# A change to a kernel

A Trainium2 kernel in raw Bass. Each change is traced through the code before it is run; then its result is given, and at the end why.

## The inputs

From the reference program:

~~~python
kernel_name = 'mk_seq_postln_d1_jaxref_r4_b46bf4'
~~~

The reference program's inputs, by name, type and shape:

~~~text
L0_attn_x: float32 [2, 2048, 256]
L0_attn_w_qkv: float32 [768, 256]
L0_attn_w_o: float32 [256, 256]
L0_attn_ln1_g: float32 [256]
L0_attn_ln1_b: float32 [256]
L0_attn_ln2_g: float32 [256]
L0_attn_ln2_b: float32 [256]
L0_attn_mlp_w1: float32 [1024, 256]
L0_attn_mlp_b1: float32 [1024]
L0_attn_mlp_w2: float32 [256, 1024]
L0_attn_mlp_b2: float32 [256]
L0_ffn_wqkv: float32 [2, 256, 1536]
L0_ffn_q_scale: float32 [2, 64]
L0_ffn_k_scale: float32 [2, 64]
L0_ffn_wo: float32 [2, 512, 256]
L0_ffn_ln_g: float32 [2, 256]
L0_ffn_ln_b: float32 [2, 256]
L0_ffn_w1: float32 [2, 256, 1364]
L0_ffn_b1: float32 [2, 1364]
L0_ffn_w2: float32 [2, 682, 256]
L0_ffn_b2: float32 [2, 256]
~~~

## The kernel

This version passes the check below. Parts that the changes do not touch are left out, as marked.

~~~python
from contextlib import ExitStack
import concourse.bass as bass
import numpy as np
from concourse import mybir
F32 = mybir.dt.float32
F32R = mybir.dt.float32r
I32 = mybir.dt.int32
ALU = mybir.AluOpType
ACT = mybir.ActivationFunctionType
AX = mybir.AxisListType
P = 128
B, SEQ, D = 2, 2048, 256
TOK = B * SEQ
NCH = TOK // P
U = 4
ITERS = NCH // U
KD = D // P
# ... lines 18 to 26 left out
class Attention:
    def __init__(self, heads, dim, rows, row_step):
# ... lines 29 to 37 left out
        self.WCOLS = KD * self.QKV + self.KO * D
# ... lines 39 to 43 left out
class Mlp:
    def __init__(self, hidden, gated, turns, z_banks, first_z_banks, early):
# ... lines 46 to 55 left out
        self.WCOLS = KD * self.IN + self.NF * D
MLP_A = Mlp(4 * D, False, (0, 4, 5, 6, 7, 3), (1, 2), (0, 1), 4)
MLP_B = Mlp(int(D * 4 * 2 / 3), True, (0, 2, 6, 7, 1, 3), (4, 5), (0, 2), 2)
WA = max(ATT_A.WCOLS, ATT_B.WCOLS)
WM = max(MLP_A.WCOLS, MLP_B.WCOLS)
A_FIRST, A_LAST = -4, NCH + 2
def a_chunk(n):
    return 0 <= n < NCH
# ... lines 64 to 66 left out
    before, now = (n - 1) % 3, n % 3
# ... lines 68 to 84 left out
def build(nc, io):
# ... lines 86 to 90 left out
    with ctx:
# ... lines 92 to 95 left out
        psum = ctx.enter_context(nc.psum_tensor("psum", [P, 8, 512], F32))
        bank = [psum[:, i, :] for i in range(8)]
        work = bank[0:3]
        scores = bank[3:5]
        probs_t = bank[5:7]
        heads_out = bank[7]
# ... lines 102 to 121 left out
        g_h32 = sbuf("g_h32", [P, KD, GT])
        g_h_hi, g_h_lo = sbuf("g_h_hi", [P, KD, GT], F32R), sbuf("g_h_lo", [P, KD, GT], F32R)
# ... lines 124 to 176 left out
        wm_raw = sbuf("wm_raw", [P, MLP_A.WCOLS], at=a_ctx)
# ... lines 178 to 201 left out
        SA = sems("a", """load0 load1 load2 load3 res0 res1 store0 store1 params phase_set
            ln_step ln_rstd z_ready xt_ready h32_ready h_hi h_lo
            projected v_copied qk_twice stack_t kt_hi kt_lo qt_rounded qt_ready
            scores_ready max_ready exp_ready pt_ready pt_copied select_ready pv_done head_copied
            out_steps o_ready o_hi o_lo y_ready""")
        SB = sems("b", """load0 load1 load2 load3 res0 res1 store0 store1 params
# ... lines 208 to 210 left out
            inv_ready inv_wide inv_spread r_copied o_scaled o_hi o_lo wo_ready y_ready""")
        mlp_names = """load0 load1 old0 old1 store out_store params stats aggr var rstd z_ready xt_ready h32_ready h_hi h_lo h_lo_pool
            in_ready gate_ready hid_ready u_hi u_lo_dve u_lo_pool y_ready y_added res_ready
            f_sum f_stats f_var f_rstd fin_ready"""
        MA = sems("ma", " ".join(n for n in mlp_names.split() if n not in ("hid_ready", "u_lo_pool", "out_store")))
        MB = sems("mb", mlp_names)
        def mlp_behind(layer):
            return (MLP_A, MA) if layer == 0 else (MLP_B, MB)
# ... lines 219 to 228 left out
        def sp_attention_a(sp):
# ... lines 230 to 235 left out
            def store(n):
                sp.wait_ge(S["y_ready"], n + 1)
# ... lines 238 to 253 left out
            for s in range(A_FIRST, A_LAST):
# ... lines 255 to 261 left out
                if s == 2 * U + 8:
                    for i in range(2):
                        sp.wait_ge(S[f"store{i}"], 16 + 16 * U)
                    sp_mlp(sp, MLP_A, MA, None, opening=True)
            for i in range(2):
                sp.wait_ge(S[f"store{i}"], 16 + 16 * (NCH // 2))
        def sp_attention(sp, layer, opening=False):
# ... lines 269 to 278 left out
            def store(n):
                sp.wait_ge(S["y_ready"], g0 + n + 1)
# ... lines 281 to 316 left out
        def sp_mlp(sp, c, S, layer, opening=False):
            def token_rows(ap, start, cols=slice(0, D), n=GT):
                return ap[start:start + n, cols].rearrange("(c p) d -> p c d", p=P)
            def load_old(t_local, slot):
                sp.dma_start(g_old[slot][:], token_rows(io["x"] if c is MLP_A else x_state, t_local * GT)).then_inc(
                    S[f"old{slot}"], 16)
            def load(t_local, slot):
                s = S[f"load{slot}"]
                halves = [g_in[slot][:, :, i, :] for i in range(3)]
                if c is MLP_A:
# ... lines 327 to 337 left out
            def store(t_local, t):
                sp.wait_ge(S["fin_ready"], t + 1)
                if c is MLP_A:
# ... lines 341 to 345 left out
            if opening == "last":
# ... lines 347 to 351 left out
                at = SEQ if c is MLP_A else (layer + 1) * (TOK + P) + SEQ
                sp.dma_start(x_state_sh[at:at + 1, :], zero_row[0:1, 1, :]).then_inc(zero_rows_stored, 16)
                return
            if opening:
# ... lines 356 to 359 left out
                if c is MLP_A:
# ... lines 361 to 390 left out
                sp.wait_ge(S["store"], base * n + n * NGRP)
                return
            else:
                for half in range(2):
                    sp.wait_ge(S["fin_ready"], base + NGRP + half)
                    sp.dma_start(token_rows(io["out"], (NGRP - 1) * GT + half * 2 * P, n=2 * P),
                                 g_fin[:, 2 * half:2 * half + 2, :]).then_inc(S["out_store"], 16)
            sp.wait_ge(S["out_store"], base * 16 + 16 * NGRP + 32)
        @block.sync
        def _(sp):
            for e in range(2):
                sp.sem_inc(SA[f"store{e}"], 16)
                sp.sem_inc(SB[f"store{e}"], 32)
            sp.sem_inc(MA["store"], 32)
            sp.sem_inc(MB["store"], 32)
            sp.sem_inc(MB["out_store"], 16)
            sp_attention_a(sp)
            sp.wait_ge(first_zero_stored, 16 * (LAYERS + 2))
            sp_mlp(sp, MLP_A, MA, None)
            for layer in range(LAYERS):
                sp_attention(sp, layer)
# ... lines 412 to 418 stand in the diff
            return nc.tensor.matmul(out, a_lo, b_hi, start=False, stop=last)
        def pe_attention_a(pe):
            c, S = ATT_A, SA
            W0, W1, W2, O = bank[0], bank[1], bank[2], bank[3]
            wqkv_hi = wa_hi[:, 0:KD * c.QKV].rearrange("p (k n) -> p k n", k=KD)
            wqkv_lo = wa_lo[:, 0:KD * c.QKV].rearrange("p (k n) -> p k n", k=KD)
            wo_hi = wa_hi[:, KD * c.QKV:c.WCOLS].rearrange("p (k n) -> p k n", k=c.KO)
            wo_lo = wa_lo[:, KD * c.QKV:c.WCOLS].rearrange("p (k n) -> p k n", k=c.KO)
            def transpose_z(m):
                pe.wait_ge(S["z_ready"], m + 1)
                if m > 0:
                    pe.wait_ge(S["h32_ready"], m)
                if a_chunk(m - 2):
                    pe.wait_ge(S["qt_ready"], m - 1)
                if a_chunk(m - 4):
                    pe.wait_ge(S["o_ready"], 2 * (m - 4) + 2)
                for k in range(KD):
                    mm = nc.tensor.transpose(W1[:, k * P:k * P + P], z[:, k * P:k * P + P], ident[:])
                mm.then_inc(S["xt_ready"], 1)
            def project(out, c0, w):
                for k in range(KD):
                    mm = product3(out[:, 0:w], h_hi[:, k * P:k * P + P], h_lo[:, k * P:k * P + P],
                                  wqkv_hi[:, k, c0:c0 + w], wqkv_lo[:, k, c0:c0 + w], k == 0, k == KD - 1)
                return mm
            def project_qk(n):
# ... lines 444 to 447 left out
                if n > 0:
                    pe.wait_ge(S["kt_lo"], n)
                project(W0, 0, 512).then_inc(S["projected"], 1)
            def project_v(n):
                pe.wait_ge(S["h32_ready"], min(n + 2, NCH))
                if n > 0:
                    pe.wait_ge(S["qt_ready"], n)
                if n > 2:
                    pe.wait_ge(S["o_lo"], n - 2)
# ... lines 457 to 468 left out
            def scores(n, p):
                if p == 0:
                    pe.wait_ge(S["kt_lo"], n + 1)
                    pe.wait_ge(S["qt_ready"], n + 1)
# ... lines 473 to 475 left out
                for j in range(2):
                    t = 2 * p + j
                    for part in range(2):
                        for g in range(4):
                            rows = slice(32 * g, 32 * g + 32)
                            out = bank[4 + g][:, j * 256:j * 256 + 256].rearrange("p (a k) -> p a k", a=2)
                            if a_batch_first(n):
                                mm = nc.tensor.matmul(out[:, now, :], q_t[rows, t, n % 2, :], k_t[part][rows, t, n % 3, :],
                                                      start=part == 0, stop=part == 1)
                            else:
                                mm = nc.tensor.matmul(out, q_t[rows, t, n % 2, :], k_t[part][rows, t, pair, :],
                                                      start=part == 0, stop=part == 1)
                mm.then_inc(S["scores_ready"], 2)
            def transpose_probs(i):
                pe.wait_ge(S["exp_ready"], i + 1)
                if i > 0:
                    pe.wait_ge(S["pt_copied"], i)
                for k in range(4):
                    mm = nc.tensor.transpose(W2[:, k * P:k * P + P], a_probs[:, i % 2, k, :], ident[:])
                mm.then_inc(S["pt_ready"], 1)
            def values(n, p):
                if n + p > 0:
                    pe.wait_ge(S["head_copied"], 2 * n + p)
# ... lines 499 to 505 stand in the diff
                    t = 2 * p + j
                    for m, probs_of in blocks:
                        for g in range(4):
                            mm = nc.tensor.matmul(O[32 * g:32 * g + 32, t * P:t * P + P], v_aug[:, m % VRING, 4 * t + g, :],
                                                  probs_of[:, 2 * p + g // 2, 2 * (g % 2) + j, :],
                                                  start=(m == blocks[0][0]), stop=(m == n), tile_position=(0, 32 * g))
                mm.then_inc(S["pv_done"], 1)
            def transpose_heads(n):
                pe.wait_ge(S["head_copied"], 2 * n + 2)
# ... lines 515 to 538 stand in the diff
                                  wo_hi[:, k, :], wo_lo[:, k, :], k == 0, k == KD - 1)
                mm.then_inc(S["out_steps"], 1)
            for s in a_steps():
                if s == NCH:
                    break
                if a_chunk(s):
# ... lines 545 to 552 stand in the diff
                    project_qk(s + 1)
                if a_chunk(s):
                    transpose_probs(4 * s)
                if a_chunk(s - 1):
                    values(s - 1, 1)
                if a_chunk(s):
                    scores(s, 1)
                    transpose_probs(4 * s + 1)
                if a_chunk(s + 1):
# ... lines 562 to 590 stand in the diff
            c, S, g0 = ATT_B, SB, layer * NCH
            W0, W1, W2, O = bank[0], bank[2], bank[1], bank[3]
            mlp, behind = mlp_behind(layer)
            early = [bank[i] for i in mlp.Z]
            wqkv_hi = wa_hi[:, 0:KD * c.QKV].rearrange("p (k n) -> p k n", k=KD)
            wqkv_lo = wa_lo[:, 0:KD * c.QKV].rearrange("p (k n) -> p k n", k=KD)
            wo_hi = wa_hi[:, KD * c.QKV:c.WCOLS].rearrange("p (k n) -> p k n", k=c.KO)
            wo_lo = wa_lo[:, KD * c.QKV:c.WCOLS].rearrange("p (k n) -> p k n", k=c.KO)
            def transpose_x(n):
                pe.wait_ge(S[f"load{n % U}"], b_load_count(layer, n))
                if n == 2:
                    pe.wait_ge(S["v_copied"], g0 + 1)
                    if layer > 0:
                        pe.wait_ge(behind["y_added"], 4 * NGRP * layer - 1)
                if n == 3:
                    pe.wait_ge(S["h_lo"], g0 + 3)
                if n > 3:
                    pe.wait_ge(S["v_copied"], g0 + n - 1)
                    pe.wait_ge(S["r_copied"], g0 + n - 3)
                src = x_in[:, n % U, :, :].rearrange("p a d -> p (a d)")
                out = early[0][:, n * D:n * D + D] if n < 2 else W2
                for k in range(KD):
                    mm = nc.tensor.transpose(out[:, k * P:k * P + P], src[:, k * P:k * P + P], ident[:])
                mm.then_inc(S["xt_ready"], 1)
            def project(n, part, out):
                for k in range(KD):
                    mm = product3(out[:], b_h_hi[:, n % 2, k * P:k * P + P], b_h_lo[:, n % 2, k * P:k * P + P],
                                  wqkv_hi[:, k, part * 512:part * 512 + 512], wqkv_lo[:, k, part * 512:part * 512 + 512],
                                  k == 0, k == KD - 1)
# ... lines 620 to 629 left out
            def project_k(n):
# ... lines 631 to 634 left out
                elif n == 1:
                    pe.wait_ge(S["k_squared"], g0 + 1)
                project(n, 1, W1 if n else early[1])
            def project_v(n):
                if n == 0:
                    pe.wait_ge(S["q_squared"], g0 + 1)
                elif n == 1:
# ... lines 642 to 654 left out
            def scores(n, r):
# ... lines 656 to 662 left out
                if n > 2 and r == 0:
                    pe.wait_ge(S["y_ready"], g0 + n - 2)
                pair, now = a_keys(n)
                at = n % 3 if b_batch_first(n) else pair
                for j in range(2):
                    t = 2 * r + j
                    outs = []
                    for b in range(2):
                        out = bank[4 + 2 * r + b][:, j * 256:j * 256 + 256].rearrange("p (a k) -> p a k", a=2)
# ... lines 672 to 678 left out
            def transpose_probs(n, r):
                i = 2 * (g0 + n) + r
                pe.wait_ge(S["exp_ready"], i + 1)
                if n == NCH - 1 and r == 1:
                    pe.wait_ge(S["y_ready"], g0 + NCH - 2)
                now = a_keys(n)[1]
                for k in range(4):
                    for half in (now,) if b_batch_first(n) else (0, 1):
                        at = (k % 2) * 256 + half * P
                        mm = nc.tensor.transpose(bank[4 + 2 * r + k // 2][:, at:at + P], b_probs[:, r, k, half, :], ident[:])
                mm.then_inc(S["pt_ready"], 1)
            def values(n, r):
                i = 2 * (g0 + n) + r
                pe.wait_ge(S["pt_act"], i + 1)
                pe.wait_ge(S["pt_dve"], i + 1)
                if r == 0:
                    pe.wait_ge(S["v_copied"], g0 + max(n + 1, 2))
                    if n > 0:
                        pe.wait_ge(S["o_scaled"], g0 + n)
                now = a_keys(n)[1]
                blocks = [(n, now)] if b_batch_first(n) else [(n - 1, 1 - now), (n, now)]
                for j in range(2):
                    t = 2 * r + j
                    for m, half in blocks:
                        for b in range(2):
                            rows, h = slice(64 * b, 64 * b + 64), 2 * t + b
                            mm = nc.tensor.matmul(O[rows, t * P:t * P + P], v_tok[m % U][:, h * 64:h * 64 + 64],
                                                  b_pt[:, r, 2 * j + b, half, :], start=(m == blocks[0][0]), stop=(m == n),
                                                  tile_position=(0, 64 * b))
                mm.then_inc(S["pv_done"], 1)
            def spread_inverse(n):
                pe.wait_ge(S["inv_wide"], g0 + n + 1)
                pe.wait_ge(S["v_copied"], g0 + min(n + 3, NCH))
                if n == NCH - 2:
                    pe.wait_ge(S["y_ready"], g0 + NCH - 3)
# ... lines 714 to 718 left out
            def out_project(n):
                if n == NCH - 4:
                    pe.wait_ge(S["r_copied"], g0 + NCH - 2)
                elif n == NCH - 3:
                    pe.wait_ge(S["max_ready"], 2 * (g0 + NCH))
                elif n == NCH - 1:
                    pe.wait_ge(S["pt_dve"], 2 * (g0 + NCH) - 1)
                else:
                    pe.wait_ge(S["pt_act"], 2 * (g0 + min(n + 2, NCH - 1)) + 1)
                pe.wait_ge(S["o_hi"], g0 + n + 1)
                pe.wait_ge(S["o_lo"], g0 + n + 1)
                for k in range(c.KO):
                    mm = product3(bank[b_out(n)][:, 0:D], b_o_hi[:, k * P:k * P + P], b_o_lo[:, k * P:k * P + P],
                                  wo_hi[:, k, :], wo_lo[:, k, :], k == 0, k == c.KO - 1)
                mm.then_inc(S["wo_ready"], 1)
# ... lines 734 to 745 left out
            for s in b_steps():
# ... lines 747 to 749 left out
                if b_chunk(s - 1):
                    values(s - 1, 0)
                    values(s - 1, 1)
                    spread_inverse(s - 1)
                if s == NCH + 1:
                    pe.wait_ge(S["pt_act"], 2 * (g0 + NCH))
                    pe.wait_ge(S["pt_dve"], 2 * (g0 + NCH))
                    pe_mlp(pe, MLP_B, MB, layer, opening=1)
                if s == NCH - 1:
                    out_project(s - 2)
# ... lines 760 to 769 left out
                if s == NCH - 2:
                    out_project(s - 2)
                if b_chunk(s):
                    transpose_probs(s, 1)
                if s == NCH - 1:
                    pe.wait_ge(S["kt_copied"], g0 + NCH)
                    pe.wait_ge(S["qt_copied"], g0 + NCH)
                    pe_mlp(pe, MLP_B, MB, layer, opening="z")
# ... lines 778 to 782 left out
                if b_chunk(s - 2) and s not in (NCH - 2, NCH - 1):
                    out_project(s - 2)
                if s == NCH:
                    pe_mlp(pe, MLP_B, MB, layer, opening=0)
                if b_chunk(s + 2):
                    project_v(s + 2)
            pe.wait_ge(S["y_ready"], g0 + NCH)
        def b_load_count(layer, n):
            return 48 * (layer * (NCH // U) + n // U + 1)
        def hidden_bank(c, f, part=0):
            return bank[c.TURNS[(2 * f + part if c.gated else f) % 6]]
        def z_bank(c, t, k):
            return bank[(c.FIRST_Z if t % NGRP == 0 else c.Z)[k]]
        B_LOWS = [("u_lo_dve", 1), ("u_lo_pool", 1), ("u_lo_dve", 2), ("u_lo_pool", 2), ("u_lo_pool", 3), ("u_lo_dve", 3)]
        def pe_mlp(pe, c, S, layer, opening=None):
            w1_hi = wm_hi[:, 0:KD * c.IN].rearrange("p (k n) -> p k n", k=KD)
            w1_lo = wm_lo[:, 0:KD * c.IN].rearrange("p (k n) -> p k n", k=KD)
            w2_hi = wm_hi[:, KD * c.IN:c.WCOLS].rearrange("p (k n) -> p k n", k=c.NF)
            w2_lo = wm_lo[:, KD * c.IN:c.WCOLS].rearrange("p (k n) -> p k n", k=c.NF)
            y_banks = [[bank[i] for i in c.Y[0:2]], [bank[i] for i in c.Y[2:4]]]
            def transpose_z(t, banks):
                pe.wait_ge(S["z_ready"], t + 1)
                for k in range(KD):
                    for i in range(4):
                        mm = nc.tensor.transpose(bank[banks[k]][:, i * P:i * P + P], g_z[:, i, k * P:k * P + P], ident[:])
                mm.then_inc(S["xt_ready"], 1)
            def hidden(t, f, steady):
# ... lines 810 to 813 left out
                elif per * f in (2, 4) and steady:
# ... lines 815 to 817 left out
                elif c.gated:
# ... lines 819 to 821 left out
                for out, c0, w in targets:
                    for k in range(KD):
                        mm = product3(out[0:w, :], w1_hi[:, k, c0:c0 + w], w1_lo[:, k, c0:c0 + w],
                                      g_h_hi[:, k, :], g_h_lo[:, k, :], k == 0, k == KD - 1)
                    mm.then_inc(S["in_ready"], 1)
            def down(t, half):
# ... lines 828 to 849 left out
                mm.then_inc(S["y_ready"], 1)
# ... lines 851 to 887 left out
        def _(pe):
            pe.wait_ge(consts_loaded, 32)
            pe_attention_a(pe)
            pe_mlp(pe, MLP_A, MA, None)
            for layer in range(LAYERS):
                pe_attention(pe, layer)
                pe_mlp(pe, MLP_B, MB, layer)
# ... lines 895 to 901 left out
        def dve_attention_a(v):
            c, S = ATT_A, SA
            W0, W1, W2 = bank[0], bank[1], bank[2]
# ... lines 905 to 922 left out
            def gain_bias(m):
# ... lines 924 to 930 left out
                for k in range(KD):
                    ins = nc.vector.tensor_scalar(h32[:, k * P:k * P + P], W1[:, k * P:k * P + P],
                                                  vec_a[:, k:k + 1], vec_a[:, 2 + k:3 + k], ALU.mult, ALU.add)
                ins.then_inc(S["h32_ready"], 1)
            def low_k_t(n):
                v.wait_ge(S["kt_hi"], n + 1)
                now = n % 3
                nc.vector.tensor_tensor(k_t[1][:, :, now, :], W0[:].rearrange("p (t q) -> p t q", q=P),
                                        k_t[0][:, :, now, :].bitcast(F32), ALU.subtract).then_inc(S["kt_lo"], 1)
            def finish_q_t(n):
# ... lines 941 to 945 left out
                nc.vector.scalar_tensor_tensor(q_t[:, :, n % 2, :], W1[:].rearrange("p (t q) -> p t q", q=P), row_kind[:, 0:1],
                                               q_rounded[:].bitcast(F32), ALU.mult, ALU.subtract).then_inc(S["qt_ready"], 1)
# ... lines 948 to 951 left out
                if i == 0:
                    v.wait_ge(S["params"], 32)
                    v.wait_ge(consts_set, 1)
                v.wait_ge(S["scores_ready"], i + 1)
                data = big[:].unsqueeze(2).to_broadcast([P, 4, P]) if a_batch_first(n) else s[:, :, 1 - now, :]
                nc.vector.copy_predicated(s[:, :, now, :], picks, data).then_inc(S["max_ready"], 1)
                v.wait_ge(S["max_ready"], 2 * i + 1)
                nc.vector.tensor_reduce(a_neg_max[:, n % 2, r, :], s[:, :, now, :], AX.X, ALU.min).then_inc(S["max_ready"], 1)
            def normalize_heads(n):
                v.wait_ge(S["out_steps"], 3 * n + 1)
                src = W1[:].rearrange("p (h d) -> p h d", d=32)
                nc.vector.reciprocal(a_inv[:], src[:, :, 16]).then_inc(S["o_ready"], 1)
                v.wait_ge(S["o_ready"], 2 * n + 1)
                nc.vector.tensor_tensor(heads(a_o), src[:, :, 0:16], a_inv[:].unsqueeze(2).to_broadcast([P, 16, 16]),
                                        ALU.mult).then_inc(S["o_ready"], 1)
            def split_o(n):
                v.wait_ge(S["o_hi"], n + 1)
                nc.vector.tensor_tensor(a_o_lo, W1[:, D:2 * D], a_o_hi.bitcast(F32), ALU.subtract).then_inc(S["o_lo"], 1)
            def add_residual(n):
                v.wait_ge(S["out_steps"], 3 * n + 3)
                v.wait_ge(S[f"res{n % 2}"], 16 * (n // 2 + 1))
# ... lines 973 to 982 stand in the diff
                if a_chunk(s + 2):
                    gain_bias(s + 2)
# ... lines 985 to 992 stand in the diff
                    dve_mlp(v, MLP_A, MA, None, opening=1)
                if a_chunk(s + 4):
# ... lines 995 to 1010 stand in the diff
            def heads(ap):
                return ap.rearrange("p (h d) -> p h d", d=c.DH)
            def h_low(n):
                v.wait_ge(S["h_hi"], g0 + n + 1)
                nc.vector.tensor_tensor(b_h_lo[:, n % 2, :], W2[:, 0:D], b_h_hi[:, n % 2, :].bitcast(F32),
                                        ALU.subtract).then_inc(S["h_lo"], 1)
            def norms(n, i):
                v.wait_ge(S[["q_squared", "k_squared"][i]], g0 + n + 1)
                nc.vector.tensor_reduce(norm2[:, 8 * i:8 * i + 8], heads(squares[i][:, n % 2, :]), AX.X,
                                        ALU.add).then_inc(S["norm2_part"], 1)
                if i == 0:
                    v.wait_ge(S["norm2_part"], 2 * (g0 + n) + 2)
                    if g0 + n > 0:
                        v.wait_ge(S["rnorm_ready"], g0 + n)
                    nc.vector.tensor_scalar_max(norm2c[:], norm2[:], 1e-24).then_inc(S["norm2_ready"], 1)
            def rotate_q(n):
                v.wait_ge(S["rope_ready"], g0 + n + 1)
                rotate(nc.vector, 0, n, S["q_parts"])
                v.wait_ge(S["q_parts"], 4 * (g0 + n) + 3)
                nc.vector.tensor_tensor(cos_part[0][:], cos_part[0][:], squares[0][:, n % 2, :], ALU.add).then_inc(S["q_parts"], 1)
            def rotate_first_k():
# ... lines 1032 to 1053 left out
            def maxima(n, r):
# ... lines 1055 to 1062 left out
                for k in range(4):
                    out = masked[:, r, k, :, :].rearrange("p a q -> p (a q)")
                    src = bank[4 + 2 * r + k % 2][:, (k // 2) * 256:(k // 2) * 256 + 256]
# ... lines 1066 to 1079 left out
            def scale_o(n):
                v.wait_ge(S["r_copied"], g0 + n + 1)
                v.wait_ge(S["pv_done"], 2 * (g0 + n) + 2)
                if g0 + n > 0:
                    v.wait_ge(S["o_lo"], g0 + n)
                nc.vector.tensor_tensor(b_o[:], O[:], b_inv_t[:], ALU.mult).then_inc(S["o_scaled"], 1)
            def add_residual(n):
                v.wait_ge(S["wo_ready"], g0 + n + 1)
                v.wait_ge(S[f"res{n % 2}"], 16 * ((g0 + n) // 2 + 1))
                v.wait_ge(S[f"store{n % 2}"], 32 + 32 * ((g0 + n) // 2))
                nc.vector.tensor_tensor(y_out[:, n % 2, :], bank[b_out(n)][:, 0:D], x_res[:, n % 2, :], ALU.add).then_inc(S["y_ready"], 1)
            if opening == 1:
                v.wait_ge(S["h_hi"], g0 + 2)
                nc.vector.tensor_tensor(b_h_lo[:].rearrange("p n d -> p (n d)"), bank[mlp_behind(layer)[0].Z[0]][:],
# ... lines 1094 to 1106 left out
            if opening == 4:
                if layer == 0:
                    v.wait_ge(MA["f_sum"], NGRP)
# ... lines 1110 to 1112 left out
            for s in b_steps():
# ... lines 1114 to 1116 left out
                if s == NCH - 1:
                    dve_mlp(v, MLP_B, MB, layer, opening=0)
                    add_residual(s - 2)
                if b_chunk(s + 1) and s + 1 > 0:
                    rotate_q(s + 1)
                if s == 0:
                    scale_rotated(s + 1)
                    h_low(s + 3)
                    dve_mlp(v, *mlp_behind(layer), None if layer == 0 else layer - 1, opening="finish")
                if b_chunk(s - 1):
                    scale_o(s - 1)
                if s == NCH - 1:
                    dve_mlp(v, MLP_B, MB, layer, opening=1)
# ... lines 1130 to 1134 left out
                if s == NCH - 2:
                    add_residual(s - 2)
# ... lines 1137 to 1144 left out
                if s == NCH - 1:
                    dve_mlp(v, MLP_B, MB, layer, opening=2)
                    dve_mlp(v, MLP_B, MB, layer, opening=3)
# ... lines 1148 to 1152 left out
                if s == -1:
                    h_low(2)
                    dve_mlp(v, *mlp_behind(layer), None if layer == 0 else layer - 1, opening="finish_stats")
                if b_chunk(s - 2) and s not in (NCH - 2, NCH - 1):
                    add_residual(s - 2)
        def b_copy_probs(copy, n, r, pair):
            src = bank[4 + 2 * r + pair].rearrange("p (k a q) -> p k a q", k=2, a=2)
# ... lines 1160 to 1174 left out
        def m_load_count(c, t, slot):
            per = 16 if c is MLP_A else 48
            return (t - slot) * (per // 2) + per
        def dve_mlp(v, c, S, layer, opening=None):
            vec = vec_a if c is MLP_A else vec_b
            g0c = 4 if c is MLP_A else 0
# ... lines 1181 to 1199 left out
            def gain_bias(t):
                v.wait_ge(S["xt_ready"], t + 1)
                for k in range(KD):
                    nc.vector.tensor_scalar(g_h32[:, k, :], z_bank(c, t, k)[:], vec[:, g0c + k:g0c + k + 1],
                                            vec[:, g0c + 2 + k:g0c + 3 + k], ALU.mult, ALU.add).then_inc(S["h32_ready"], 1)
# ... lines 1205 to 1228 left out
            def add_product(t, slot, half):
# ... lines 1230 to 1233 left out
                v.wait_ge(S["y_ready"], t * 2 + (half + 1))
                for i in range(2 * half, 2 * half + 2):
                    y = bank[c.Y[i]]
# ... lines 1237 to 1254 left out
            def finish(t, slot, at=slice(0, 4), more=0):
                if at.start == 0:
                    if c is MLP_A:
# ... lines 1258 to 1331 left out
        def _(v):
# ... lines 1333 to 1336 left out
            dve_mlp(v, MLP_A, MA, None)
            for layer in range(LAYERS):
                dve_attention(v, layer)
                dve_mlp(v, MLP_B, MB, layer)
# ... lines 1341 to 1344 left out
        def act_attention_a(a):
            c, S = ATT_A, SA
            W0, W1, W2, O = bank[0], bank[1], bank[2], bank[3]
            def h_high(m):
                a.wait_ge(S["h32_ready"], m + 1)
# ... lines 1350 to 1373 left out
            def round_q_t(n):
# ... lines 1375 to 1377 left out
                else:
                    a.wait_ge(S["qt_ready"], n)
                nc.scalar.activation(q_rounded[:].rearrange("p t q -> p (t q)"), W1[:], ACT.Copy,
                                     scale=row_kind[:, 1:2]).then_inc(S["qt_rounded"], 1)
            def exponentials(i):
# ... lines 1383 to 1386 left out
                now = a_keys(n)[1]
                for k in range(4):
                    b, j = k // 2, k % 2
                    at = j * 256 + now * P
                    ins = nc.scalar.activation(a_probs[:, i % 2, k, :], bank[4 + 2 * (i % 2) + b][:, at:at + P], ACT.Exp,
                                               bias=a_neg_max[:, n % 2, r, k:k + 1], scale=-1.0)
                ins.then_inc(S["exp_ready"], 1)
            def copy_probs(i):
                n, r = a_round(i)
                a.wait_ge(S["pt_ready"], i + 1)
                if n > 0:
                    a.wait_ge(S["pv_done"], 2 * (n - 1) + r // 2 + 1)
                nc.scalar.activation(p_now[:, r, :, :].rearrange("p h q -> p (h q)"), W2[:], ACT.Copy).then_inc(S["pt_copied"], 1)
            def copy_heads(n, p):
                a.wait_ge(S["pv_done"], 2 * n + p + 1)
                if n > 0:
                    a.wait_ge(S["out_steps"], 3 * n - 2)
                at = slice(p * D, p * D + D)
                nc.scalar.activation(head_t[:, at], O[:, at], ACT.Copy).then_inc(S["head_copied"], 1)
            def o_high(n):
                a.wait_ge(S["out_steps"], 3 * n + 2)
                a.wait_ge(S["xt_ready"], min(n + 5, NCH))
# ... lines 1409 to 1417 stand in the diff
                if a_chunk(s + 1):
                    copy_twice(s + 1, 1)
                if a_chunk(s):
                    exponentials(4 * s + 1)
# ... lines 1422 to 1427 stand in the diff
                    copy_probs(4 * s + 1)
                if a_chunk(s + 1):
                    copy_v(s + 1)
                if a_chunk(s):
                    exponentials(4 * s + 2)
# ... lines 1433 to 1438 stand in the diff
                if a_chunk(s + 2):
                    h_high(s + 2)
                if s + 2 == 0:
                    for k in range(SPLIT):
# ... lines 1443 to 1450 stand in the diff
            early = [bank[i] for i in mlp_behind(layer)[0].Z]
            def h_high(n):
                a.wait_ge(S["xt_ready"], g0 + n + 1)
                a.wait_ge(S["projected"], 3 * g0 + b_projected(n - 2, 2))
                nc.scalar.activation(b_h_hi[:, n % 2, :], W2[:, 0:D], ACT.Copy).then_inc(S["h_hi"], 1)
            def copy_qk(n, i):
                parts, squared = (("q_parts", "q_squared"), ("k_parts", "k_squared"))[i]
                a.wait_ge(S["projected"], 3 * g0 + b_projected(n, i))
                if g0 + n >= 2:
                    a.wait_ge(S[parts], 4 * (g0 + n - 1))
                src = (W0, W1)[i] if n else early[i]
                nc.scalar.activation(qk[i][:, n % 2, :], src[:], ACT.Copy)
                nc.scalar.activation(squares[i][:, n % 2, :], src[:], ACT.Square).then_inc(S[squared], 1)
            def copy_v(n):
                a.wait_ge(S["projected"], 3 * g0 + b_projected(n, 2))
                if n >= U:
                    a.wait_ge(S["pv_done"], 2 * (g0 + n - U + 1) + 2)
                nc.scalar.activation(v_tok[n % U][:], (early[0], bank[3], W2)[min(n, 2)][:], ACT.Copy).then_inc(S["v_copied"], 1)
            def k_t_high(n):
                a.wait_ge(S["qk_t"], 2 * (g0 + n) + 1)
                if n >= 3:
# ... lines 1472 to 1502 left out
            def o_high(n):
                a.wait_ge(S["o_scaled"], g0 + n + 1)
                if g0 + n > 0:
                    a.wait_ge(S["wo_ready"], g0 + n)
                nc.scalar.activation(b_o_hi[:], b_o[:], ACT.Copy).then_inc(S["o_hi"], 1)
# ... lines 1508 to 1511 left out
            if opening == 2:
                if layer == 0:
                    a.wait_ge(MA["fin_ready"], NGRP - 1)
# ... lines 1515 to 1522 left out
            for s in b_steps():
# ... lines 1524 to 1547 left out
                if b_chunk(s - 1):
                    o_high(s - 1)
                if s == NCH - 1:
                    act_mlp(a, MLP_B, MB, layer, opening=True)
# ... lines 1552 to 1555 left out
        def act_mlp(a, c, S, layer, opening=False):
            vec, b0 = (vec_a, 8) if c is MLP_A else (vec_b, 10)
            def h_high(t):
                a.wait_ge(S["h32_ready"], t * KD + KD)
                nc.scalar.activation(g_h_hi[:], g_h32[:], ACT.Copy).then_inc(S["h_hi"], 1)
            def gates(t, f):
                r = c.rows[f]
                if c.gated:
                    a.wait_ge(S["in_ready"], t * (2 * c.NF - 1) + 2 * f + 1)
                    if f >= RING:
                        a.wait_ge(S["hid_ready"], t * c.NF + (f - RING + 1))
                else:
                    a.wait_ge(S["in_ready"], t * c.NF + (f + 1))
                    if f >= RING:
                        a.wait_ge(S["u_lo_dve"], t * c.NF + (f - RING + 1))
                rows = slice(0, P) if r == P else slice(64, 64 + r)
                nc.scalar.activation(gate[f % RING][0:r, :], hidden_bank(c, f)[rows, :], ACT.Gelu,
                                     bias=vec[rows, b0 + f:b0 + f + 1]).then_inc(S["gate_ready"], 1)
            def high(t, f):
                r = c.rows[f]
                src = hid if c.gated else gate
                a.wait_ge(S["hid_ready"] if c.gated else S["gate_ready"], t * c.NF + (f + 1))
                nc.scalar.activation(u_hi[0:r, f, :], src[f % RING][0:r, :], ACT.Copy).then_inc(S["u_hi"], 1)
            def group(t, more, pieces):
                overlap = not more and next_layer(layer) < LAYERS
                if overlap:
                    act_attention(a, next_layer(layer), opening=1)
                gates(t, 0)
                for f in range(c.NF):
                    if f + 1 < c.NF:
                        gates(t, f + 1)
                    high(t, f)
                    if f < len(pieces):
                        split_high(a, w_raw, wa_hi, wa_loaded, wa_hi_done, ATT_B.WCOLS, pieces[f], 1 if layer is None else layer + 2)
                if more:
                    h_high(t + 1)
                if overlap:
                    act_attention(a, next_layer(layer), opening=2)
            base = 0 if layer is None else layer * NGRP
            if opening:
                h_high(base)
                return
            for t in range(NGRP):
                group(base + t, t + 1 < NGRP, wa_pieces(layer, t))
        @block.scalar
        def _(a):
            act_attention_a(a)
            act_mlp(a, MLP_A, MA, None)
            for layer in range(LAYERS):
                act_attention(a, layer)
                act_mlp(a, MLP_B, MB, layer)
        def pool_attention_a(pool):
            S = SA
            def inverse_std(m):
                pool.wait_ge(S["ln_step"], 3 * m + 3)
                if m > 0:
                    pool.wait_ge(S["z_ready"], m)
                nc.gpsimd.tensor_tensor(rstd[:], var_eps[:], minus_half[:, 0:1], ALU.pow).then_inc(S["ln_rstd"], 1)
            def h_low(m):
                pool.wait_ge(S["h_hi"], m + 1)
                nc.gpsimd.tensor_tensor(h_lo, h32[:], h_hi.bitcast(F32), ALU.subtract).then_inc(S["h_lo"], 1)
            def select(i):
                r = i % 4
                pool.wait_ge(S["pt_copied"], i + 1)
                now, before = p_now[:, r, :, :], p_before[:, r, :, :]
                if not a_batch_first(i // 4):
                    nc.gpsimd.affine_select(before, now, [[0, 4], [-1, P]], ALU.is_ge, 0.0, base=-1, channel_multiplier=1)
                nc.gpsimd.affine_select(now, now, [[0, 4], [1, P]], ALU.is_ge, 0.0, base=0, channel_multiplier=-1).then_inc(
                    S["select_ready"], 1)
            nc.gpsimd.memset(v_aug[:].rearrange("p n h d -> p (n h d)"), 1.0).then_inc(S["phase_set"], 1)
            pool.wait_ge(consts_set, 1)
            for s in a_steps():
                if a_chunk(s + 1):
                    h_low(s + 1)
                if a_chunk(s - 1):
                    select(4 * s - 2)
# ... lines 1632 to 1641 stand in the diff
                if s == NCH - 3:
                    pool_mlp(pool, MLP_A, MA, None, opening=0)
            pool.wait_ge(S["y_ready"], NCH)
        def pool_attention(pool, layer, opening=False):
            S, g0 = SB, layer * NCH
            def tables(n):
                pool.wait_ge(S[f"load{n % U}"], b_load_count(layer, n))
                if n == 0:
                    pool.wait_ge(S["params"], 64 + 16 * layer)
                if g0 + n > 0:
                    pool.wait_ge(S["q_parts"], 4 * (g0 + n))
                    pool.wait_ge(S["k_parts"], 4 * (g0 + n))
                nc.gpsimd.tensor_tensor(rope[:].rearrange("p a d -> p (a d)"), rope_in[:, n % U, :],
                                        rope_scale[:].rearrange("p a d -> p (a d)"), ALU.mult).then_inc(S["rope_ready"], 1)
            def rotate_k(n):
                if g0 + n > 0:
                    pool.wait_ge(S["k_rot"], g0 + n)
                pool.wait_ge(S["rope_ready"], g0 + n + 1)
                pool.wait_ge(S["norm2_part"], 2 * (g0 + n) + 1)
                rotate(nc.gpsimd, 1, n, S["k_parts"])
                pool.wait_ge(S["k_parts"], 4 * (g0 + n) + 3)
                nc.gpsimd.tensor_tensor(cos_part[1][:], cos_part[1][:], squares[1][:, n % 2, :], ALU.add).then_inc(S["k_parts"], 1)
# ... lines 1664 to 1668 left out
            def o_low(n):
                pool.wait_ge(S["o_hi"], g0 + n + 1)
                nc.gpsimd.tensor_tensor(b_o_lo[:], b_o[:], b_o_hi[:].bitcast(F32), ALU.subtract).then_inc(S["o_lo"], 1)
# ... lines 1672 to 1705 left out
            pool.wait_ge(S["y_ready"], g0 + NCH)
        def pool_mlp(pool, c, S, layer, opening=None):
# ... lines 1708 to 1714 left out
            def residual(t, slot, steady):
# ... lines 1716 to 1718 left out
                src = g_in[slot][:, :, 0:2, :] if c is MLP_A else g_in[slot][:, :, 0:3:2, :]
# ... lines 1720 to 1731 left out
            def group(t, slot, more, before, steady, pieces):
# ... lines 1733 to 1745 left out
                elif more:
# ... lines 1747 to 1770 left out
        def _(pool):
            pool_attention_a(pool)
            pool_mlp(pool, MLP_A, MA, None)
# ... lines 1774 to 1869 left out
~~~

## The check

Each version is built for the chip and then run in the instruction-level simulator with its race detector on. The run must end, and the outputs must be finite and agree with the reference within bounds. A version can fail by a data race, a semaphore race, a deadlock, NaN or inf, wrong values, a read of memory that it has not written, or a refusal by the build. The simulator fills memory that was never written with NaN and refuses most reads of bytes that still belong to an earlier tile.

## Change 1, to the kernel above

~~~diff
--- before.py
+++ after.py
@@ -412,7 +412,7 @@
                 sp_mlp(sp, MLP_B, MB, layer)
             sp.wait_ge(zero_rows_stored, 32 * LAYERS)
         def a_out(n):
-            return bank[3 if n < NCH - 2 else 2]
+            return bank[3 if n < NCH - 3 else 2]
         def product3(out, a_hi, a_lo, b_hi, b_lo, first, last):
             nc.tensor.matmul(out, a_hi, b_hi, start=first, stop=False)
             nc.tensor.matmul(out, a_hi, b_lo, start=False, stop=False)
@@ -499,7 +499,7 @@
                 if p == 0:
                     pe.wait_ge(S["v_copied"], n + 1)
                     if a_chunk(n - 2):
-                        pe.wait_ge(S["y_ready"], n - 1)
+                        pe.wait_ge(S["y_ready"], min(n - 1, NCH - 3))
                 pe.wait_ge(S["select_ready"], 4 * n + 2 * p + 2)
                 blocks = [(n, p_now)] if a_batch_first(n) else [(n - 1, p_before), (n, p_now)]
                 for j in range(2):
@@ -515,24 +515,24 @@
                 pe.wait_ge(S["qt_ready"], min(n + 3, NCH))
                 if n > 0:
                     pe.wait_ge(S["o_lo"], n)
-                if n == NCH - 2:
-                    pe.wait_ge(MA["h32_ready"], KD)
                 for r in range(4):
                     mm = nc.tensor.transpose(W1[:, r * P:r * P + P], head_t[:, r * P:r * P + P], ident[:])
                 mm.then_inc(S["out_steps"], 1)
             def transpose_o(n):
                 pe.wait_ge(S["o_ready"], 2 * n + 2)
+                if n == NCH - 3:
+                    pe.wait_ge(MA["h32_ready"], KD)
                 for k in range(KD):
                     mm = nc.tensor.transpose(W1[:, D + k * P:D + k * P + P], a_o[:, k * P:k * P + P], ident[:])
                 mm.then_inc(S["out_steps"], 1)
             def out_project(n):
                 pe.wait_ge(S["o_hi"], n + 1)
                 pe.wait_ge(S["o_lo"], n + 1)
-                if n < NCH - 2:
+                if n < NCH - 3:
                     pe.wait_ge(S["head_copied"], 2 * n + 4)
                 else:
                     pe.wait_ge(S["pt_copied"], 4 * NCH)
-                if n == NCH - 1:
+                if n > NCH - 3:
                     pe.wait_ge(S["y_ready"], n)
                 for k in range(KD):
                     mm = product3(a_out(n)[:, 0:D], a_o_hi[:, k * P:k * P + P], a_o_lo[:, k * P:k * P + P],
@@ -545,8 +545,13 @@
                     scores(s, 0)
                 if a_chunk(s - 1):
                     transpose_probs(4 * s - 1)
-                if a_chunk(s - 2):
+                if a_chunk(s - 2) and s < NCH - 1:
                     transpose_o(s - 2)
+                if s == NCH - 1:
+                    pe.wait_ge(S["kt_lo"], NCH)
+                    pe.wait_ge(S["qt_ready"], NCH)
+                    pe.wait_ge(S["o_ready"], 2 * (NCH - 3) + 2)
+                    pe_mlp(pe, MLP_A, MA, None, opening="z")
                 if a_chunk(s + 2):
                     transpose_z(s + 2)
                 if a_chunk(s + 1):
@@ -562,29 +567,29 @@
                     project_v(s + 1)
                     transpose_k(s + 1)
                 if s == NCH - 1:
-                    pe.wait_ge(S["kt_lo"], NCH)
-                    pe.wait_ge(S["qt_ready"], NCH)
-                    pe.wait_ge(S["o_lo"], NCH - 2)
-                    pe_mlp(pe, MLP_A, MA, None, opening="z")
-                if a_chunk(s - 2):
+                    transpose_o(NCH - 3)
+                elif a_chunk(s - 2):
                     out_project(s - 2)
                 if a_chunk(s + 1):
                     transpose_q(s + 1)
                 if a_chunk(s):
                     transpose_probs(4 * s + 2)
                     values(s, 0)
-                if a_chunk(s - 1):
+                if s == NCH - 1:
+                    pe_mlp(pe, MLP_A, MA, None, opening=0)
+                elif a_chunk(s - 1):
                     transpose_heads(s - 1)
             transpose_probs(4 * NCH - 1)
+            pe_mlp(pe, MLP_A, MA, None, opening=1)
+            out_project(NCH - 3)
+            transpose_heads(NCH - 2)
+            values(NCH - 1, 1)
             transpose_o(NCH - 2)
-            pe_mlp(pe, MLP_A, MA, None, opening=0)
-            values(NCH - 1, 1)
+            pe_mlp(pe, MLP_A, MA, None, opening=2)
             out_project(NCH - 2)
-            pe_mlp(pe, MLP_A, MA, None, opening=1)
             transpose_heads(NCH - 1)
-            pe_mlp(pe, MLP_A, MA, None, opening=2)
+            pe_mlp(pe, MLP_A, MA, None, opening=3)
             transpose_o(NCH - 1)
-            pe_mlp(pe, MLP_A, MA, None, opening=3)
             out_project(NCH - 1)
             pe.wait_ge(S["y_ready"], NCH)
         def pe_attention(pe, layer, opening=False):
@@ -973,10 +978,10 @@
                 v.wait_ge(S[f"store{n % 2}"], 16 + 16 * (n // 2))
                 nc.vector.tensor_tensor(y_out[:, n % 2, :], a_out(n)[:, 0:D], x_res[:, n % 2, :], ALU.add).then_inc(S["y_ready"], 1)
             for s in a_steps():
+                if s == NCH:
+                    add_residual(NCH - 3)
                 if a_chunk(s - 2):
                     normalize_heads(s - 2)
-                if s == NCH:
-                    dve_mlp(v, MLP_A, MA, None, opening=3)
                 if a_chunk(s):
                     maxima(4 * s)
                     maxima(4 * s + 1)
@@ -985,8 +990,10 @@
                     if s + 2 == 0:
                         for k in range(SPLIT):
                             split_low(v, nc.vector, w_raw, wa_lo, wa_hi, wa_hi_done, wa_split, c.WCOLS, k, 0)
-                if a_chunk(s - 2):
+                if a_chunk(s - 2) and s != NCH - 1:
                     split_o(s - 2)
+                if s == NCH - 1:
+                    dve_mlp(v, MLP_A, MA, None, opening=2)
                 if a_chunk(s + 3):
                     normalize(s + 3)
                 if s == NCH - 2:
@@ -995,16 +1002,19 @@
                     layer_norm_stats(s + 4)
                 if a_chunk(s):
                     maxima(4 * s + 2)
+                if s == NCH - 1:
+                    dve_mlp(v, MLP_A, MA, None, opening=3)
+                if a_chunk(s):
                     maxima(4 * s + 3)
-                if a_chunk(s - 2):
+                if s == NCH - 1:
+                    split_o(NCH - 3)
+                elif a_chunk(s - 2):
                     add_residual(s - 2)
                 if a_chunk(s + 1):
                     low_k_t(s + 1)
                     finish_q_t(s + 1)
                 if s == NCH - 3:
                     dve_mlp(v, MLP_A, MA, None, opening=0)
-                if s == NCH - 1:
-                    dve_mlp(v, MLP_A, MA, None, opening=2)
         def dve_attention(v, layer, opening=False):
             c, S, g0 = ATT_B, SB, layer * NCH
             W0, W1, W2, O = bank[0], bank[2], bank[1], bank[3]
@@ -1409,9 +1419,12 @@
                 nc.scalar.activation(a_o_hi, W1[:, D:2 * D], ACT.Copy).then_inc(S["o_hi"], 1)
             for s in a_steps():
                 if a_chunk(s - 1):
-                    copy_heads(s - 1, 0)
+                    if s < NCH:
+                        copy_heads(s - 1, 0)
                     copy_probs(4 * s - 1)
-                if a_chunk(s - 2):
+                    if s == NCH:
+                        copy_heads(s - 1, 0)
+                if a_chunk(s - 2) and s != NCH - 1:
                     o_high(s - 2)
                 if a_chunk(s):
                     exponentials(4 * s)
@@ -1422,6 +1435,8 @@
                     copy_probs(4 * s)
                 if a_chunk(s + 1):
                     copy_twice(s + 1, 0)
+                if s == NCH - 1:
+                    act_mlp(a, MLP_A, MA, None, opening=True)
                 if a_chunk(s - 1):
                     copy_heads(s - 1, 1)
                 if a_chunk(s):
@@ -1433,6 +1448,8 @@
                 if a_chunk(s + 1):
                     round_k_t(s + 1)
                     round_q_t(s + 1)
+                if s == NCH - 1:
+                    o_high(NCH - 3)
                 if a_chunk(s):
                     exponentials(4 * s + 3)
                     copy_probs(4 * s + 2)
@@ -1443,8 +1460,6 @@
                         split_high(a, w_raw, wa_hi, wa_loaded, wa_hi_done, c.WCOLS, k, 0)
                 if 4 <= s < 4 + SPLIT:
                     split_high(a, wm_raw, wm_hi, wm_loaded, wm_hi_done, MLP_A.WCOLS, s - 4, 0)
-                if s == NCH - 1:
-                    act_mlp(a, MLP_A, MA, None, opening=True)
         def act_attention(a, layer, opening=False):
             c, S, g0 = ATT_B, SB, layer * NCH
             W0, W1, W2 = bank[0], bank[2], bank[1]
@@ -1632,10 +1647,11 @@
                     select(4 * s - 1)
                 if 5 <= s < 5 + SPLIT:
                     split_low(pool, nc.gpsimd, wm_raw, wm_lo, wm_hi, wm_hi_done, wm_split, MLP_A.WCOLS, s - 5, 0)
-                if s == NCH:
+                if a_chunk(s):
+                    select(4 * s)
+                if s == NCH - 1:
                     pool_mlp(pool, MLP_A, MA, None, opening=1)
                 if a_chunk(s):
-                    select(4 * s)
                     select(4 * s + 1)
                 if a_chunk(s + 4):
                     inverse_std(s + 4)
~~~

### Trace

1. The diff in order, with NCH=32 and KD=2.
 - `a_out`: chunk 29 moves from bank 3 to bank 2.
 - `values`: the `y_ready` wait is capped at 29.
 - `transpose_heads` loses the `MA["h32_ready"]` wait, and `transpose_o(29)` gains it.
 - `out_project`: chunk 29 waits `pt_copied` 128; chunks 30 and 31 wait `y_ready` n.
 - PE s=31: the MLP "z" transposes (banks 0 and 1) come early, `transpose_o(29)` comes late, `out_project(29)` and `transpose_heads(30)` go to the tail, and opening 0 enters the loop. The tail is reordered.
 - DVE: `add_residual(29)` moves to s=32, opening 2 to earlier in s=31, opening 3 into s=31, `split_o(29)` to late s=31.
 - ACT: `copy_heads(31,0)` follows `copy_probs(127)`; `act_mlp` opening comes earlier; `o_high(29)` comes later.
 - Pool: opening 1 sits between `select(124)` and `select(125)`.

2. Does the `out_steps` numbering still hold? The users expect heads(n)=3n+1, o(n)=3n+2, out(n)=3n+3. At s=30 the PE issues transpose_o(28), out_project(28), transpose_heads(29), giving 86, 87, 88. Then come transpose_o(29)=89, out_project(29)=90, heads(30)=91, o(30)=92, out(30)=93, heads(31)=94, o(31)=95, out(31)=96. Every value matches its wait.

3. Bank 1 under "z". MLP_A has first z banks (0, 1), and each transpose group fills 512 columns. Are old readers of W1 finished? heads(29) is read by `normalize_heads(29)`, which ends at `o_ready` 60, the value waited for. `W1[:, D:2*D]` of chunk 28 was read by ACT and DVE before `o_lo` 29, awaited in `transpose_heads(29)`. The q transpose of chunk 31 ends with `qt_ready` 32, awaited. Bank 0's last reader is `low_k_t(31)`, covered by `kt_lo` 32. Dropping the `o_lo` 30 wait matters only if transpose_o(29) precedes "z", and it now follows.

4. The moved guard. transpose_o(29) writes bank 1 columns 256 to 511, where z block k=1 lies. It waits `MA["h32_ready"]` 2. `gain_bias` increments once per k, so 2 means that both reads of the z banks are done. heads(30) is later on the same PE queue, so it inherits this wait. It also waits `o_lo` 30, so chunk 29's o has been read by both engines. Bank 1 is ordered.

5. Bank 3. out_project(28) waits `head_copied` 60, and DVE's add_residual(28) gives `y_ready` 29. values(30,0) waits min(29,29)=29; values(31,0) waits min(30,29)=29. Chunk 29 is no longer in bank 3, so 29 suffices. values(31,1) waits `head_copied` 63, that is copy_heads(31,0). No collision with the ACT read remains.

6. Bank 2. out_project(29) waits `pt_copied` 128, after the last copy of W2. It is the first user of bank 2 for output. out_project(30) waits `y_ready` 30, add_residual(29); out_project(31) waits 31. The final `y_ready` 32 wait stands before MLP group 1 can use banks 1 and 2.

7. Banks 0 and 4 to 6 for hidden tiles: TURNS begins 0, 4, 5, 6. The bodies of the openings are left out; the turn order and `early`=4 fit one tile per opening. Opening 0 then uses bank 0 after h_hi, which itself follows `h32_ready` 2. Opening 1 uses bank 4: exponentials(126) read banks 4 and 5, and transpose_probs(126) waited `exp_ready` 127. Openings 2 and 3 follow transpose_probs(127), which waited 128. Only opening 0 now precedes that transpose, and bank 0 has no score data.

8. Could s=31 form a cycle? DVE: normalize_heads(29), maxima(124), maxima(125), opening 2. The latter needs the PE "z", which needs transpose_probs(123) and `o_ready` 60. transpose_probs(123) needs `exp_ready` 124 and `pt_copied` 123, from ACT s=30. This closes.
 ACT: copy_heads(30,0) needs `pv_done` 61 and `out_steps` 88; copy_probs(123); exponentials(124), (125); copy_probs(124); then h_high, needing `h32_ready` 2. The PE reaches "z" with none of the work after h_high. transpose_probs(124) needs `pt_copied` 124, earlier on ACT.
 copy_heads(30,1) needs `pv_done` 62: values(30,1) needs `head_copied` 61 and `select_ready` 124, Pool's select(123).

9. Continue. Pool: select(124) needs `pt_copied` 125, then opening 1, then select(125). Its body is left out; the separate `h_lo_pool` name points to the low half, fed by ACT's h_high. values(31,0) waits `select_ready` 126, which follows. DVE: maxima(126), opening 3, maxima(127), split_o(29). ACT: o_high(29) needs `out_steps` 89; transpose_o(29) follows only transpose_probs(125). Then exponentials(127) needs maxima(127), which stands before split_o(29) on DVE. No circle forms.

10. Tail. transpose_probs(127) needs `exp_ready` 128 and `pt_copied` 127; ACT's copy_probs(126) needs only `pt_ready` 127. out_project(29) needs o_hi 30, o_lo 30, `pt_copied` 128. heads(30) needs `head_copied` 62 and gives 91. copy_heads(31,0) waits exactly 3*31-2=91, then values(31,1) has 63 and `select_ready` 128 from Pool s=32. Suspicion: in the old ACT order o_high(30) followed copy_heads(31,0); does it still find its producer? transpose_o(30) follows values(31,1) on PE and needs `o_ready` 62, whose DVE work follows add_residual(29) with `out_steps` 90. Available. copy_heads(31,1) needs `pv_done` 64, already issued before transpose_o(30).

11. Single buffers. `a_o` is rewritten by normalize_heads(30) after 91, past transpose_o(29)=89. `a_o_hi` is rewritten after 92, past out_project(29)=90; `a_o_lo` after o_hi 31. `head_t` is rewritten after 91. o_high(29) still waits `xt_ready` 32. DVE s=33 runs normalize, split and residual for 31; every chunk gets one residual. y_out slot 1 for chunk 29 waits `store1` 240, which is the store of chunk 27.

12. Weighing. The riskiest new access is the early "z" write over bank 1, closed by `o_ready` 60 and `qt_ready` 32, with its reverse closed by `MA["h32_ready"]` 2 before transpose_o(29). The residual risk sits in the unprinted opening bodies and SBUF placement. The printed lines show consistent waits and no cycle, so a pass is expected.

Verdict before the run: it passes the check (chance of passing: 86 in 100).

### Result

The version passed the check.

## Why change 1 passed

A near version deadlocked:

~~~text
DeadlockException: Deadlock detected!
simulate(): machine quiescent with 14 timeline(s) still parked — deadlock:
  Core 0: PE waits for DVE, DVE waits for PE.
  The program has branches, so an instruction said to be still to come may never run.
  Core 0: PE is stuck at I-5738 (Matmult, kernel.py:526): a_o_ready (Sem144) is 60 and must be >= 62. DVE I-17279 (Reciprocal, kernel.py:967) would add 1, but DVE is stuck at it; 3 more instructions would add to it.
[cut]
~~~

From that version to this one:

~~~diff
--- before.py
+++ after.py
@@ -578,13 +578,14 @@
                 if s == NCH - 1:
                     pe_mlp(pe, MLP_A, MA, None, opening=0)
-                if a_chunk(s - 1):
+                elif a_chunk(s - 1):
                     transpose_heads(s - 1)
             transpose_probs(4 * NCH - 1)
             pe_mlp(pe, MLP_A, MA, None, opening=1)
+            out_project(NCH - 3)
+            transpose_heads(NCH - 2)
+            values(NCH - 1, 1)
             transpose_o(NCH - 2)
-            out_project(NCH - 3)
-            values(NCH - 1, 1)
+            pe_mlp(pe, MLP_A, MA, None, opening=2)
             out_project(NCH - 2)
-            pe_mlp(pe, MLP_A, MA, None, opening=2)
             transpose_heads(NCH - 1)
             pe_mlp(pe, MLP_A, MA, None, opening=3)
@@ -978,8 +979,8 @@
                 nc.vector.tensor_tensor(y_out[:, n % 2, :], a_out(n)[:, 0:D], x_res[:, n % 2, :], ALU.add).then_inc(S["y_ready"], 1)
             for s in a_steps():
+                if s == NCH:
+                    add_residual(NCH - 3)
                 if a_chunk(s - 2):
                     normalize_heads(s - 2)
-                if s == NCH:
-                    add_residual(NCH - 3)
                 if a_chunk(s):
                     maxima(4 * s)
@@ -1419,6 +1420,9 @@
             for s in a_steps():
                 if a_chunk(s - 1):
-                    copy_heads(s - 1, 0)
+                    if s < NCH:
+                        copy_heads(s - 1, 0)
                     copy_probs(4 * s - 1)
+                    if s == NCH:
+                        copy_heads(s - 1, 0)
                 if a_chunk(s - 2) and s != NCH - 1:
                     o_high(s - 2)
~~~

The place most likely to break is the PE tail after `transpose_probs(4 * NCH - 1)`. `normalize_heads(30)` on DVE waits `out_steps` 91, a plain count that does not name its producer. Here `out_project(NCH - 3)` makes it 90 and `transpose_heads(NCH - 2)` makes it 91. `transpose_o(NCH - 2)` comes later, so its wait for `o_ready` 62 can be met.

The near version ran `transpose_heads(30)` inside the loop, so it was only step 90. PE then stood at `transpose_o(30)` before `out_project(29)`. Step 91 could come only from PE going on, and `o_ready` stayed at 60. The message shows exactly this: 60 against 62, with DVE stuck at the `Reciprocal`. What prevents it is that `out_project(NCH - 3)` and `transpose_heads(NCH - 2)` both stand before `transpose_o(NCH - 2)`.

The new order needs the ACT change too. `out_project(29)` waits `pt_copied` 128, given by `copy_probs(127)`, while `copy_heads(31, 0)` waits `out_steps` 91. With the old ACT order these would form another cycle (not run); now `copy_probs(127)` comes first.

The deciding rule is in the code: a counting wait must be met by increments that do not sit behind the waiter. The near version's message confirms it.

On a chip. No chip run of this version is shown, and a pass in the simulator leaves that open.

The trace in hindsight. The forecast was right. Steps 2 and 10 decided it: 89, 90, 91 for `transpose_o(29)`, `out_project(29)` and heads(30), then `transpose_o(30)`. Step 10 gave both waits, 128 and 91, but did not say why `copy_probs(127)` must precede `copy_heads(31, 0)`.

Step 9 is false in "transpose_o(29) follows only transpose_probs(125)": `values(30, 1)` and the "z" opening also precede it, and it waits `MA["h32_ready"]` 2. Step 10 is false in "needs only `pt_ready` 127": `copy_probs(126)` also waits `pv_done` 62. Neither breaks the argument, since `values(30, 1)` gives that 62.

Steps 7, 8 and 9 rested on left-out MLP opening bodies; the pass settles for the simulator that they neither deadlock nor race.

To carry over. When steps that share one counting semaphore are reordered, renumber every increment in the new issue order. Then check, for each waiter, that the increment completing its count does not sit behind something that waits on that waiter, including on a third engine.
